# A change to a kernel

A Trainium2 kernel in raw Bass. Each change is traced through the code before it is run; then its result is given, and at the end why.

## The inputs

From the reference program:

~~~python
kernel_name = 'mk_cond_seq_d2_seqx_r8_5b48ae'
~~~

The reference program's inputs, by name, type and shape:

~~~text
x: float32 [32, 128, 128]
cond_1024: float32 [32, 128]
mask_BxSxSx11_ik0: int32 [32, 128, 128, 11]
L0_cond_W_mod: float32 [128, 768]
L0_cond_b_mod: float32 [768]
L0_cond_W_qkv: float32 [128, 3072]
L0_cond_W_out: float32 [1024, 128]
L0_cond_b_out: float32 [128]
L0_cond_W1: float32 [128, 512]
L0_cond_b1: float32 [512]
L0_cond_W2: float32 [512, 128]
L0_cond_b2: float32 [128]
L1_cond_W_self: float32 [128, 256]
L1_cond_b_self: float32 [128]
L1_cond_w_bias: float32 [11]
L1_cond_b_bias: float32 []
L1_cond_Wq: float32 [2, 128, 128]
L1_cond_bq: float32 [2, 128]
L1_cond_Wk: float32 [2, 128, 128]
L1_cond_bk: float32 [2, 128]
L1_cond_Wout: float32 [2, 16, 8, 128]
L1_cond_bout: float32 [2, 128]
~~~

## The kernel

This version passes the check below. Parts that the changes do not touch are left out, as marked.

~~~python
import numpy as np
import concourse.bass as bass
from concourse import mybir
from contextlib import ExitStack
B, T, D = 32, 128, 128
PAIRS = B // 2
HEADS, DH = 16, 64
INNER = HEADS * DH
CHUNKS = INNER // 128
MLP = 512
MCH = MLP // 128
EPS = 1e-5
QSCALE = DH ** -0.5
NG = 20
L = 11
GH, GD = 16, 8
# ... lines 17 to 20 left out
BM = 2 * NG
ROWCH = B * NG // 128
# ... lines 23 to 33 left out
        self.parts = parts
# ... lines 35 to 37 left out
def zero_wait(eng, s, value):
    if not isinstance(value, int) or value > 0:
        eng.wait_ge(s, value)
KEPT = 12
def setup_phase(nc, g, a, ctx):
    def sb(name, shape, dt=F32):
        return ctx.enter_context(nc.sbuf_tensor(name, shape, dt))
    def sem(name):
        return ctx.enter_context(nc.semaphore(name))
# ... lines 47 to 82 left out
    def sync(sp):
# ... lines 84 to 92 left out
        kept = [(g.w_out[:], a["w_out"].rearrange("(c p) f -> p c f", c=CHUNKS)),
                (g.b1T[:], a["b1T"]), (g.w2[:], a["w2"].rearrange("(c p) f -> p c f", c=MCH)),
                (g.gqk_w[:], a["gqkT"]), (g.gqk_b[:], a["gbT"]), (g.gout_w[:], a["w_goutT"]),
# ... lines 96 to 102 left out
        for dst, src in kept:
            sp.dma_start(dst, src).then_inc(g.kept_loaded, 16)
    def gpsimd(pool):
        pool.memset(g.ident[:], 0.0).then_inc(ident_steps, 1)
        pool.wait_ge(ident_steps, 1)
        pool.affine_select(out=g.ident[:], in_=g.ident[:], compare_op=ALU.not_equal, fill=1.0, base=0,
                           pattern=[[-1, 128]], channel_multiplier=1).then_inc(ident_steps, 1)
        small = [(b2T[:], a["b2T"]),
                 (b_gate[:], a["b_mod"][ROW_OF * 128:ROW_OF * 128 + 128].partition_broadcast(B)),
                 (b_out[:], a["b_out"].partition_broadcast(B))]
        for dst, src in small:
            pool.dma_start(dst, src).then_inc(small_loaded, 16)
# ... lines 115 to 119 left out
    def scalar(act):
        act.wait_ge(cond_loaded, 16)
        act.activation(sigT[:], cT[:], ACT.Exp, scale=-1.0).then_inc(sig_exp, 1)
        for n in ORDER:
            act.wait_ge(wqkv_loaded[n], 16)
            cols = slice(n * SPLIT, (n + 1) * SPLIT)
            act.activation(g.wq_hi[:, cols], w_raw[:, cols], ACT.Copy,
                           scale=QSCALE if n < 2 else 1.0).then_inc(hi_ready, 1)
        act.wait_ge(w1_loaded, 16)
        act.activation(g.w1_hi[:], w1_raw[:], ACT.Copy).then_inc(hi_ready, 1)
# ... lines 130 to 136 left out
    def save_columns(dve, part):
        dve.wait_ge(cols_ready, 1)
        dve.wait_ge(b_modT_loaded, 16)
        for n, j in list(enumerate(COL_OF))[part]:
# ... lines 141 to 154 left out
    def split(dve, k):
        n = ORDER[k]
        cols = slice(n * SPLIT, (n + 1) * SPLIT)
# ... lines 158 to 162 left out
    def split_keys(pool):
        cols = slice(ORDER[1] * SPLIT, (ORDER[1] + 1) * SPLIT)
# ... lines 165 to 170 left out
    def multiply_identity(pe, count):
        for n in range(count):
            pe.matmul(g.bank[2][:, 0:128], g.ident[:], g.ident[:], start=True, stop=True)
    def tensor(pe):
        pe.wait_ge(ident_steps, 2)
        multiply_identity(pe, WARM)
        pe.wait_ge(silu_steps, 3)
        pe.wait_ge(wmod_loaded, 16)
        for n, j in enumerate(COL_OF):
            last = pe.matmul(col_ps[:, n, :], w_mod[:, j, :], siluT[:], start=True, stop=True)
        last.then_inc(cols_ready, 1)
# ... lines 182 to 195 left out
def edge_phase(nc, g, ctx):
    def sem(name):
        return ctx.enter_context(nc.semaphore(name))
    TS = T // PAIRS
    CELLS = BM + ROWCH * TS
    raw = g.early[:, 0:CELLS * L].bitcast(I32).rearrange("p (r l) -> p r l", l=L)
    val = g.early[:, CELLS * L:2 * CELLS * L].rearrange("p (r l) -> p r l", l=L)
    off = g.early[:, 0:PAIRS * BM]
# ... lines 204 to 208 left out
    sums_turned = sem("e_sums_turned")
    off_made = sem("e_off_made")
    adj_p = g.adj.rearrange("(i b) t m l -> i b t m l", b=2)
    MAIN = 16
    REST = NG - MAIN
    LOADS = 1 + ROWCH
    def sums_of(i, which):
        at = bass.ds(i * TS, TS) if not isinstance(i, int) else slice(i * TS, i * TS + TS)
        return g.sums[:, which].rearrange("p (j t) -> p j t", j=CELLS // TS)[:, :, at]
    def load(sp, i):
        toks = bass.ds(i * TS, TS) if not isinstance(i, int) else slice(i * TS, i * TS + TS)
        sp.dma_start(raw[:, 0:BM, :].rearrange("p r l -> p (r l)"),
                     adj_p[i][:, :, 0:NG, :].rearrange("b t m l -> t b (m l)")).then_inc(cells_loaded, 16)
        for c in range(ROWCH):
            dst = raw[:, BM + c * TS:BM + c * TS + TS, :].rearrange("p t l -> p (t l)")
            rows = g.adj[8 * c:8 * c + 8, 0:MAIN, toks, :] if c < 4 else g.adj[:, MAIN:NG, toks, :]
# ... lines 225 to 236 left out
    def sum_labels(dve, i):
        dve.wait_ge(cells_weighted, i + 1)
# ... lines 239 to 250 stand in the diff
        dve.tensor_scalar(off, g.sums[:, 0, first], 0.0, NEG, ALU.is_le, ALU.mult).then_inc(off_made, 1)
        dve.wait_ge(off_made, 1)
        dve.scalar_tensor_tensor(out=off, in0=g.sums[:, 1, first], scalar=g.b_bias[:], in1=off,
                                 op0=ALU.add, op1=ALU.add).then_inc(off_made, 1)
        dve.wait_ge(off_made, 2)
        dve.tensor_copy(g.sums[:, 0, first].rearrange("p (i j k) -> p i j k", i=PAIRS, k=TS),
                        off.rearrange("p (j i k) -> p i j k", i=PAIRS, k=TS)).then_inc(g.edges_made, 1)
    def make_turned_bias(dve):
        first = slice(0, PAIRS * BM)
        by_row = lambda t, m: t.rearrange("p (r m) -> p r m", m=m)
        from_rows = lambda bank: [(by_row(bank[:, 0:4 * T], MAIN), slice(0, MAIN)),
                                  (by_row(bank[:, 4 * T:5 * T], REST), slice(MAIN, NG))]
        dve.wait_ge(g.edges_made, 1)
        dve.wait_ge(sums_turned, 1)
        for src, at in from_rows(g.bank[0]):
# ... lines 266 to 271 stand in the diff
                                            op1=ALU.add)
        last.then_inc(g.edges_made, 1)
    return Programs(load=load, wait_raw_free=wait_raw_free, cast=cast, sum_cells=sum_cells, weigh=weigh, sum_labels=sum_labels,
                    turn_sums=turn_sums, make_bias=make_bias,
                    make_turned_bias=make_turned_bias)
def attention_phase(nc, g, ctx, setup, ffn, graph, edges):
    def sb(name, shape, dt=F32):
        return ctx.enter_context(nc.sbuf_tensor(name, shape, dt))
    def sem(name):
        return ctx.enter_context(nc.semaphore(name))
# ... lines 282 to 302 left out
    s_ps = [g.bank[n][:].rearrange("p (e j k) -> p e j k", e=2, j=4) for n in range(2)]
    t_ps = [g.bank[2][:, 512 * n:512 * n + 512] for n in range(2)]
    proj_ps = [g.bank[3][:, 512 * n:512 * n + 512] for n in range(2)]
# ... lines 306 to 319 left out
    gated = sem("gated")
# ... lines 321 to 331 left out
    def in_body(i, k):
        if i < 0:
            return k not in (V1[1], OUT)
        if i == PAIRS:
            return k == OUT
        return k == V1[1] or (i > 0 if k == OUT else i < PAIRS - 1)
# ... lines 338 to 342 left out
    def wait_saved(eng, i, k):
        eng.wait_ge(proj_saved[k % 2], task_count(i, k))
    def wait_bank(eng, i, k):
        zero_wait(eng, proj_saved[k % 2], task_count(i, k) - 1)
    def more(i, k):
        return not isinstance(i, int) or 0 <= i + k < PAIRS
    LAST = PAIRS - 1
    def run_bodies(eng, body, last_body):
        body(0)
        body(1)
        with eng.Fori(2, PAIRS - 2) as i:
            body(i)
        body(PAIRS - 2)
        last_body()
    def load_x(eng, i):
        eng.dma_start(x_in[:], g.x_p[i]).then_inc(x_loaded, 16)
    def load_residual(eng, i):
        for dst, src in ((x_gb, g.x_p[i]), (gate, g.rows_p[i][:, 0, :].partition_broadcast(128)),
                         (gate_b, g.rows_p[i][:, 1, :].partition_broadcast(128))):
            eng.dma_start(dst[:], src).then_inc(residual_loaded, 16)
    def sync(sp):
        def body(i):
            if more(i, 2):
                sp.wait_ge(xhat_ready, i * 2 + 4)
                load_x(sp, i + 2)
            if more(i, -1):
                wait_saved(sp, i, OUT)
                sp.dma_start(g.x1_p[i - 1], x1[:]).then_inc(x1_stored, 16)
                load_residual(sp, i)
            if more(i, 1):
                edges.parts["wait_raw_free"](sp, i + 1)
                edges.parts["load"](sp, i + 1)
# ... lines 375 to 383 left out
        edges.parts["load"](sp, 0)
# ... lines 385 to 387 left out
        run_bodies(sp, body, last_body)
    def gpsimd(pool):
# ... lines 390 to 397 left out
        def normalise(i, unit):
            par = unit % 2
            pool.wait_ge(rsum_ready, i * 4 + (unit + 1))
            for grp in range(2):
                heads = slice(4 * grp, 4 * grp + 4)
# ... lines 403 to 405 left out
        def body(i):
            normalise(i, 1)
            normalise(i, 2)
            if isinstance(i, int) and i == 0:
                pool.wait_ge(g.kept_loaded, KEPT * 16)
            edges.parts["weigh"](pool, i)
            if more(i, -1):
                pool.wait_ge(x1_stored, i * 16)
            add_bias(i)
            normalise(i, 3)
            if more(i, 2):
                rstd_of(i + 2)
            if more(i, 1):
                normalise(i, 4)
# ... lines 420 to 439 left out
    def tensor(pe):
        def turn_x(i):
            pe.wait_ge(xhat_ready, i * 2 + 4)
            wait_bank(pe, i, XT)
            for b in range(2):
                last = pe.transpose(proj_ps[0][:, b * T:b * T + T], xhat[:, b, :], g.ident[:])
            last.then_inc(proj_full[0], 1)
        def project_qk(i, k, parts=(None, None)):
            c = (QK0 + QK1).index(k)
            wait_bank(pe, i, k)
            for which in range(2):
                dst = proj_ps[k % 2][:, which * 256:which * 256 + 256]
                cols = slice(which * INNER + c * 128, which * INNER + c * 128 + 128)
                if parts[which] is not None:
                    setup.parts["wait_high"](pe, parts[which] + 1)
                pe.matmul(dst, g.wq_hi[:, cols], xT_hi[:], start=True, stop=False)
                pe.matmul(dst, g.wq_hi[:, cols], xT_lo[:], start=False, stop=False)
                if parts[which] is not None:
                    pe.wait_ge(g.part_split[parts[which]], 1)
# ... lines 459 to 705 left out
    def vector(dve):
# ... lines 707 to 750 left out
        def residual(i):
# ... lines 752 to 755 left out
            dve.tensor_tensor(out, out, flat(gate), ALU.mult).then_inc(gated, 1)
            dve.wait_ge(gated, i)
            dve.tensor_tensor(flat(x1), out, flat(x_gb), ALU.add).then_inc(proj_saved[1], 1)
        def body(i):
# ... lines 760 to 771 left out
            edges.parts["sum_cells"](dve, i)
# ... lines 773 to 783 left out
            edges.parts["sum_labels"](dve, i)
# ... lines 785 to 802 left out
        def last_body():
# ... lines 804 to 819 left out
            edges.parts["sum_cells"](dve, LAST)
# ... lines 821 to 823 left out
            graph.parts["set_constants"](dve)
            residual(PAIRS)
            edges.parts["sum_labels"](dve, LAST)
# ... lines 827 to 829 left out
        def save_first(k, dst):
            dve.wait_ge(proj_full[k % 2], task_count(-1, k))
            dve.tensor_copy(dst, proj_ps[k % 2]).then_inc(proj_saved[k % 2], 1)
        part = setup.parts
        part["make_silu"](dve)
# ... lines 835 to 838 left out
        part["save_columns"](dve, slice(0, 2))
        part["wait_first_columns"](dve)
        modulate(-1)
        part["split"](dve, 0)
        part["save_columns"](dve, slice(2, 5))
        for k in range(2, 4):
            part["split"](dve, k)
        part["save_rows"](dve)
        part["split"](dve, 4)
# ... lines 848 to 851 left out
        save_first(V0[0], v[:, 0, 0:512])
        part["split"](dve, 5)
        row_max(0, 1)
        save_first(QK1[2], qk[:, (QK0 + QK1).index(QK1[2])].rearrange("p w b t -> p (w b t)"))
        invert_sums(0, 0)
        ln_apply(1)
        save_first(V0[1], v[:, 1, 0:512])
        part["split_w1"](dve)
        run_bodies(dve, body, last_body)
    def store_last_x1(sp):
        wait_saved(sp, PAIRS, OUT)
        sp.dma_start(g.x1_p[PAIRS - 1], x1[:]).then_inc(x1_stored, 16)
    return Programs(sync=sync, gpsimd=gpsimd, tensor=tensor, scalar=scalar, vector=vector,
                    store_last_x1=store_last_x1)
def step_from(s, k):
    return Step(s.half + (s.par + k) // 2, (s.par + k) % 2)
def more(s, k):
    return not isinstance(s.n, int) or 0 <= s.n + k < PAIRS
def at(s, n):
    return isinstance(s.n, int) and s.n == n
def ffn_phase(nc, g, ctx, graph, edges):
    def sb(name, shape, dt=F32):
        return ctx.enter_context(nc.sbuf_tensor(name, shape, dt))
    def sem(name):
        return ctx.enter_context(nc.semaphore(name))
# ... lines 877 to 893 left out
    gatedT = sb("f_gatedT", [128, 2, T])
    table_seen = sb("f_table_seen", [128, 1])
    hid_ps = [g.bank[n][:].rearrange("p (c t) -> p c t", c=MCH) for n in range(2)]
    first_turn_ps, next_turn_ps = g.bank[0][:, 0:2 * T], g.bank[2][:, 0:2 * T]
    back_ps = g.bank[2][:, 512:512 + 2 * D]
    out_ps = [g.bank[3][:, 512 * n:512 * n + 2 * T] for n in range(2)]
    x_loaded, res_loaded = sems("f_x_loaded"), sems("f_res_loaded")
    x2_stored = g.x2_stored
    stats_made = sem("f_stats_made")
    meanvar_made = sem("f_meanvar_made")
    ln_const_set = sem("f_ln_const_set")
# ... lines 905 to 910 left out
    modulated = sem("f_modulated")
    xT_split = sem("f_xT_split")
    hid_full = sem("f_hid_full")
    gelu_done = sem("f_gelu_done")
    out_full = sem("f_out_full")
    gated = sem("f_gated")
# ... lines 917 to 931 stand in the diff
    def sync(sp, store_last_x1=None, first=False):
        def load_x(s):
            sp.dma_start(x_in[:, s.par], g.x1_p[s.n]).then_inc(x_loaded[s.par], 16)
        def body(s):
            if more(s, 4):
                sp.wait_ge(xhat_ready, step_from(s, 2).n * 2 + 2)
                if at(step_from(s, 4), PAIRS - 1):
                    sp.wait_ge(g.x1_stored, PAIRS * 16)
                load_x(step_from(s, 4))
        if first:
            sp.wait_ge(g.x1_stored, 2 * 16)
            load_x(Step(0, 0))
            load_x(Step(0, 1))
            return
# ... lines 946 to 952 stand in the diff
        def rstd_of(s):
            pool.wait_ge(meanvar_made, s.n * 2 + 2)
            pool.tensor_tensor(rstd[:], meanvar[:, :, 1], ln_const[:, 0], ALU.add).then_inc(var_eps, 1)
            pool.wait_ge(var_eps, s.n + 1)
            pool.tensor_tensor(rstd[:], rstd[:], ln_const[:, 1], ALU.pow).then_inc(rstd_made, 1)
        def store(s):
            pool.wait_ge(x2_ready, s.n + 1)
            pool.dma_start(g.x2_p[s.n], x2[:, s.par]).then_inc(x2_stored[s.par], 16)
# ... lines 961 to 966 stand in the diff
                    if at(s, PAIRS - 1):
                        pool.wait_ge(g.x1_stored, PAIRS * 16)
                    load_res(s)
        if part == "second":
            rstd_of(Step(0, 1))
            return
        if part == "first":
            pool.memset(ln_const[:, 0], EPS).then_inc(ln_const_set, 1)
            pool.memset(ln_const[:, 1], -0.5).then_inc(ln_const_set, 1)
            pool.wait_ge(ln_const_set, 2)
            rstd_of(Step(0, 0))
            return
# ... lines 979 to 985 stand in the diff
            zero_wait(pe, modulated, s.n)
            for b in range(2):
                last = pe.transpose(turn_ps(s)[:, b * T:b * T + T], xhat[:, b, :], g.ident[:])
            last.then_inc(turned, 1)
        def hidden(s, first):
            if first == 0:
                pe.wait_ge(xT_split, s.n * 2 + 2)
            for c in range(first, first + 2):
                dst, cols = hid_ps[s.par][:, c, :], slice(c * 128, c * 128 + 128)
# ... lines 995 to 998 left out
        def output(s):
            pe.wait_ge(gelu_done, s.n * 4 + 4)
            zero_wait(pe, gated, s.n - 1)
            for c in range(MCH):
                last = pe.matmul(out_ps[s.par], g.w2[:, c, :], hT[:, s.par, c, :],
                                 start=(c == 0), stop=(c == MCH - 1))
            last.then_inc(out_full, 1)
        def turn_back(s):
            pe.wait_ge(gated, s.n + 1)
            zero_wait(pe, x2_ready, s.n)
            for b in range(2):
# ... lines 1010 to 1039 stand in the diff
    def scalar(act, first=False):
        def gelu(s, first):
            act.wait_ge(hid_full, s.n * 2 + (first // 2 + 1))
            for c in range(first, first + 2):
                act.activation(hT[:, s.par, c, :], hid_ps[s.par][:, c, :], ACT.Gelu,
                               bias=g.b1T[:, c:c + 1]).then_inc(gelu_done, 1)
        def modulate(s):
# ... lines 1047 to 1052 left out
            last.then_inc(modulated, 1)
        def gate(s):
# ... lines 1055 to 1057 left out
            for b in range(2):
                last = act.activation(gatedT[:, b, :], out_ps[s.par][:, b * T:b * T + T], ACT.Identity,
# ... lines 1060 to 1065 stand in the diff
                modulate(step_from(s, 1))
# ... lines 1067 to 1079 stand in the diff
            for b in range(2):
                dve.bn_stats(stats[:, b, :], x_in[:, s.par, b, :]).then_inc(stats_made, 1)
            dve.wait_ge(stats_made, s.n * 2 + 2)
# ... lines 1083 to 1090 left out
        def copy_cols(dst, s, ready):
            at = bass.ds(s.n * 2, 2) if not isinstance(s.n, int) else slice(2 * s.n, 2 * s.n + 2)
            dve.tensor_copy(dst[:, s.par], g.modT[:, at, :]).then_inc(ready, 1)
        def split(s):
            flat = xT[:].rearrange("p b t -> p (b t)")
            dve.wait_ge(modulated, s.n + 1)
# ... lines 1097 to 1100 left out
        def residual(s):
            flat = lambda t: t[:, s.par].rearrange("p b f -> p (b f)")
            dve.wait_ge(res_loaded[s.par], s.half * 16 + 16)
            zero_wait(dve, x2_stored[s.par], s.half * 16)
            dve.wait_ge(turned_back, s.n + 1)
            dve.tensor_tensor(flat(x2), back_ps, flat(x_res), ALU.add).then_inc(x2_ready, 1)
        def sum_rows(s):
            at = bass.ds(s.n * 2, 2) if not isinstance(s.n, int) else slice(2 * s.n, 2 * s.n + 2)
            dve.wait_ge(x2_ready, s.n + 1)
            dve.reduce_sum(g.row_sums[:, at], x2[:, s.par], AX.X).then_inc(g.rows_summed, 1)
        def body(s):
            if more(s, 2) and not at(s, -1):
                moments(step_from(s, 2))
            if more(s, 1) and not at(s, -1):
# ... lines 1115 to 1120 stand in the diff
                split(step_from(s, 1))
            if more(s, -2):
# ... lines 1123 to 1128 stand in the diff
        if part == "normalise":
            normalise(Step(0, 0))
            copy_cols(mod_cols, Step(0, 0), mod_cols_ready)
            moments(Step(0, 1))
            return
        if part == "split":
# ... lines 1135 to 1141 stand in the diff
                    turn_first=lambda pe: tensor(pe, True), modulate_first=lambda act: scalar(act, True),
                    split_first=lambda dve: vector(dve, "split"), moments_first=lambda dve: vector(dve, "moments"),
                    normalise_first=lambda dve: vector(dve, "normalise"),
                    load_gelu=lambda act: load_table(act, ACT.Gelu, tables_loaded))
def graph_phase(nc, g, ctx, edges):
    def sb(name, shape, dt=F32):
        return ctx.enter_context(nc.sbuf_tensor(name, shape, dt))
    def sem(name):
        return ctx.enter_context(nc.semaphore(name))
    def sems(name):
        return [sem(f"{name}{n}") for n in range(2)]
    HC = 128 // NG
    KC = HC * NG
    GCH = -(-GH // HC)
    HM = GH * NG
# ... lines 1157 to 1168 left out
    kT = sb("g_kT", [128, 2, 2, NG])
    kvT6 = sb("g_kvT6", [128, 2, 2, HC, NG])
    k_block = sb("g_k_block", [128, 2, 2, 2, GH, NG])
    v_mask = sb("g_v_mask", [KC, GH, GD])
    v_block = sb("g_v_block", [KC, 2, 2, 2, GH, GW])
    w = sb("g_w", [128, 2, 2, GH, NG])
    w_max = sb("g_w_max", [128, 2, 2 * GH])
    wT = sb("g_wT", [KC, 2, GCH, T])
    r_sum = sb("g_r_sum", [128, 2, 2, GH])
    o = sb("g_o", [128, 2, 2, 2, GH * GD])
    o_sum = sb("g_o_sum", [128, 2, D])
# ... lines 1180 to 1188 stand in the diff
    x_loaded, res_loaded, q_row_loaded = sems("g_x_loaded"), sems("g_res_loaded"), sems("g_q_row_loaded")
    y_stored = sems("g_y_stored")
# ... lines 1191 to 1196 left out
    q_full, q_saved = sem("g_q_full"), sem("g_q_saved")
    k_full, k_saved = sem("g_k_full"), sem("g_k_saved")
# ... lines 1199 to 1213 left out
    consts_set = sem("g_consts_set")
    mask_steps = sem("g_mask_steps")
    def run_bodies(eng, body):
        for n in range(-1, 4):
            body(Step(n // 2, n % 2))
        with eng.Fori(2, PAIRS // 2 - 2) as r:
            body(Step(r, 0))
# ... lines 1221 to 1226 stand in the diff
    first_step = Step(-1, 0)
    def bias_at(s, b):
        at = s.n * BM + b * NG
        return slice(at, at + NG) if isinstance(s.n, int) else bass.ds(at, NG)
    def mask_values(pool):
# ... lines 1232 to 1234 left out
        for c in range(GCH):
            heads = min(HC, GH - c * HC)
            part = v_mask[:, c * HC:c * HC + heads, :]
            for base, mult, step_h in ((0, 1, -NG), (NG - 1, -1, NG)):
                pool.affine_select(out=part, in_=part, compare_op=ALU.is_ge, fill=0.0, base=base,
# ... lines 1240 to 1243 left out
    def set_constants(dve):
        dve.wait_ge(g.kept_loaded, KEPT * 16)
        dve.wait_ge(mask_steps, 1 + 2 * GCH)
# ... lines 1247 to 1253 left out
        dve.tensor_tensor(b_gsum[:], b_gsum[:], g.b_self[:], ALU.add).then_inc(consts_set, 1)
    def sync(sp):
# ... lines 1256 to 1260 left out
            sp.dma_start(x_res[:, s.par], g.x2_p[s.n]).then_inc(res_loaded[s.par], 16)
        def store(s):
# ... lines 1263 to 1268 stand in the diff
                load(step_from(s, 4))
            if more(s, -1):
                store(step_from(s, -1))
                if more(s, 1):
                    load_res(step_from(s, 1))
        for n in range(2):
            sp.wait_ge(g.x2_stored[n], 16)
# ... lines 1276 to 1288 stand in the diff
            pool.tensor_tensor(k_block[:, s.par, b], g.blockmask[:].rearrange("p (h m) -> p h m", h=GH).unsqueeze(1)
                               .broadcast_to([128, 2, GH, NG]),
                               kT[:, :, b, :].unsqueeze(2).broadcast_to([128, 2, GH, NG]),
                               ALU.mult).then_inc(k_block_ready, 1)
        def sum_outputs(s):
            pool.wait_ge(o_ready, unit_count(s, 1))
            pool.tensor_tensor(o_sum[:], o[:, s.par, :, 0, :], o[:, s.par, :, 1, :],
                               ALU.add).then_inc(o_added, 1)
            pool.wait_ge(o_added, s.n * 2 + 1)
            pool.tensor_tensor(o_sum[:], o_sum[:], self_b[:, s.par], ALU.add).then_inc(o_added, 1)
        def add_output_bias(s):
            zero_wait(pool, o_added, s.n * 2 - 2)
            pool.wait_ge(self_saved, s.n + 1)
            pool.tensor_tensor(self_b[:, s.par], self_nat[:, s.par],
                               b_gsum[:].unsqueeze(1).broadcast_to([128, 2, D]), ALU.add).then_inc(self_b_ready, 1)
        def body(s):
            if more(s, -1):
                sum_outputs(step_from(s, -1))
            if more(s, 1):
                add_output_bias(step_from(s, 1))
# ... lines 1309 to 1321 stand in the diff
        def self_features(s):
            pe.wait_ge(xT_saved, s.n + 1)
            zero_wait(pe, q_saved, s.n)
            for b in range(2):
                last = pe.matmul(turns_ps[:, b * D:b * D + D], xT[:, b * T:b * T + T], g.w_self[:, 0, :],
                                 start=True, stop=True)
            last.then_inc(self_full, 1)
        def turn_self(s):
            pe.wait_ge(self_saved, s.n + 1)
            for b in range(2):
                last = pe.transpose(turns_ps[:, b * T:b * T + T], self_nat[:, s.par, b, :], g.ident[:])
            last.then_inc(selfT_full, 1)
        def keys(s):
# ... lines 1335 to 1345 stand in the diff
                                 selfT[:].rearrange("p b t -> p (b t)"), start=True, stop=True)
            last.then_inc(q_full, 1)
# ... lines 1348 to 1352 left out
        def affinity(s, b):
            if b == 0:
                pe.wait_ge(q_saved, s.n + 1)
# ... lines 1356 to 1361 left out
        def turn_w(s, b):
            pe.wait_ge(exp_done, unit_count(s, b))
            if b == 0 and more(s, 1):
                pe.wait_ge(k_saved, s.n + 2)
            for d in range(2):
                zero_wait(pe, wT_saved[d], unit_count(s, b) - 1)
                flat = w[:, b, d].rearrange("p h m -> p (h m)")
                for c in range(GCH):
                    rows = min(KC, HM - c * KC)
                    last = pe.transpose(wT_ps[d][0:rows, c * T:c * T + T], flat[:, c * KC:c * KC + rows],
                                        g.ident[:])
                last.then_inc(wT_full[d], 1)
        def weights_v(s, b):
            pe.wait_ge(v_saved, unit_count(s, b))
            for d in range(2):
                pe.wait_ge(wT_saved[d], unit_count(s, b))
                for c in range(GCH):
                    rows = min(KC, HM - c * KC)
                    heads = slice(c * HC, c * HC + rows // NG)
                    last = pe.matmul(out_ps[:, d, heads, :].rearrange("p h v -> p (h v)"),
# ... lines 1382 to 1385 left out
        def body(s):
            here, nxt, second = more(s, 0), more(s, 1), more(s, 2)
            if here:
                turn_w(s, 0)
                values(s, 0)
            if nxt:
                affinity(step_from(s, 1), 0)
            if second and not at(s, -2):
                self_features(step_from(s, 2))
            if here:
                weights_v(s, 0)
            if second and not at(s, -2):
                turn_self(step_from(s, 2))
            if here:
                turn_w(s, 1)
            if more(s, 3):
                turn_x(step_from(s, 3))
            if here:
                values(s, 1)
            if nxt:
                affinity(step_from(s, 1), 1)
            if second:
                keys(step_from(s, 2))
                queries(step_from(s, 2))
            if here:
                weights_v(s, 1)
        if part == "turn":
            turn_x(zero)
            return
# ... lines 1415 to 1426 stand in the diff
        def save_selfT(s):
            act.wait_ge(selfT_full, s.n + 1)
            zero_wait(act, kv6_ready, s.n)
            act.activation(selfT[:].rearrange("p b t -> p (b t)"), turns_ps[:, 0:2 * T], ACT.Identity,
                           bias=g.b_selfT[:]).then_inc(selfT_saved, 1)
        def copy_keys(s):
            act.wait_ge(selfT_saved, s.n + 1)
            zero_wait(act, v_full, unit_count(step_from(s, -2), 1))
            act.activation(kvT6[:, s.par], selfT[:, :, 0:NG].unsqueeze(2).broadcast_to([128, 2, HC, NG]),
                           ACT.Copy).then_inc(kv6_ready, 1)
        def save_q(s):
            act.wait_ge(q_full, s.n + 1)
            for d in range(2):
                last = act.activation(qT[:, d].rearrange("p b t -> p (b t)"), turns_ps[:, d * 2 * T:d * 2 * T + 2 * T],
                                      ACT.Identity, bias=q_bias[:, d:d + 1], scale=GSCALE)
            last.then_inc(q_saved, 1)
        def save_k(s):
# ... lines 1444 to 1450 stand in the diff
            act.wait_ge(shifted, unit_count(s, b))
            flat = w[:, b].rearrange("p d h m -> p (d h m)")
            act.activation(flat, flat, ACT.Exp).then_inc(exp_done, 1)
        def save_wT(s, b):
            for d in range(2):
                act.wait_ge(wT_full[d], unit_count(s, b))
                full_rows = HM // KC
                act.activation(wT[:, d, 0:full_rows, :].rearrange("p c t -> p (c t)"),
                               wT_ps[d][0:KC, 0:full_rows * T], ACT.Copy)
                rest = HM - full_rows * KC
                act.activation(wT[0:rest, d, full_rows, :], wT_ps[d][0:rest, full_rows * T:GCH * T],
                               ACT.Copy).then_inc(wT_saved[d], 1)
        def body(s):
            here, nxt, second = more(s, 0), more(s, 1), more(s, 2)
            if here:
                save_wT(s, 0)
                weights(s, 1)
            if second and not at(s, -2):
                save_selfT(step_from(s, 2))
            if here:
                save_wT(s, 1)
            if more(s, 3):
                save_xT(step_from(s, 3))
            if nxt:
                weights(step_from(s, 1), 0)
            if second:
# ... lines 1477 to 1488 stand in the diff
            at = bass.ds(s.n * 2, 2) if not isinstance(s.n, int) else slice(2 * s.n, 2 * s.n + 2)
            dve.wait_ge(g.rows_summed, s.n + 1)
            dve.tensor_scalar(nonzero[:], g.row_sums[:, at], 0.0, None, ALU.not_equal).then_inc(nonzero_ready, 1)
        def save_self(s):
# ... lines 1493 to 1496 left out
            for b in range(2):
                last = dve.scalar_tensor_tensor(out=self_nat[:, s.par, b, :], in0=q_row[:, s.par, b, :],
                                                scalar=nonzero[:, b:b + 1], in1=turns_ps[:, b * D:b * D + D],
# ... lines 1500 to 1505 left out
        def add_bias(s, b):
            dve.wait_ge(aff_full, unit_count(s, b))
            dve.tensor_tensor(aff_ps[b], aff_ps[b],
                              g.sums[:, :, bias_at(s, b)].unsqueeze(2)
                              .broadcast_to([128, 2, GH, NG]),
# ... lines 1511 to 1515 left out
        def shift_scores(s, b):
            dve.wait_ge(max_ready, unit_count(s, b))
            dve.tensor_tensor(w[:, b], aff_ps[b], by_head(w_max[:, b]).unsqueeze(3).broadcast_to([128, 2, GH, NG]),
                              ALU.subtract).then_inc(shifted, 1)
        def invert_sums(s, b):
            dve.wait_ge(out_full, unit_count(s, b))
            dve.reciprocal(r_sum[:, b], out_ps[:, :, :, GD]).then_inc(r_sum_ready, 1)
        def save_out(s, b):
            dve.wait_ge(r_sum_ready, unit_count(s, b))
            dve.tensor_tensor(o[:, s.par, b].rearrange("p d (h v) -> p d h v", h=GH), out_ps[:, :, :, 0:GD],
# ... lines 1526 to 1534 left out
        def body(s):
            here, nxt, second = more(s, 0), more(s, 1), more(s, 2)
            if here:
                add_bias(s, 1)
            if more(s, -1):
                invert_sums(step_from(s, -1), 1)
                save_out(step_from(s, -1), 1)
            if here:
                row_max(s, 1)
                save_v(s, 0)
                shift_scores(s, 1)
            if second and not at(s, -2):
                save_self(step_from(s, 2))
            if nxt:
                add_bias(step_from(s, 1), 0)
            if here:
                invert_sums(s, 0)
                save_out(s, 0)
            if nxt:
                row_max(step_from(s, 1), 0)
            if here:
                save_v(s, 1)
            if nxt:
                shift_scores(step_from(s, 1), 0)
            if more(s, -1):
                finish(step_from(s, -1))
            if more(s, 3):
# ... lines 1562 to 1578 stand in the diff
            return ctx.enter_context(nc.sbuf_tensor(name, shape, dt))
        g = Kept()
        g.rows_d = nc.dram_tensor("rows_scratch", (B, ROWS, D), F32, kind="Internal").ap()
# ... lines 1582 to 1588 left out
        g.ident = sb("ident", [128, 128])
# ... lines 1590 to 1602 left out
        g.gqk_w = sb("gqk_w", [128, 4, D])
# ... lines 1604 to 1608 left out
        g.blockmask = sb("blockmask", [128, GH * NG])
# ... lines 1610 to 1614 left out
        g.x2_stored = [ctx.enter_context(nc.semaphore(f"x2_stored{n}")) for n in range(2)]
        g.early = sb("early", [128, 3 * INNER])
        g.sums = sb("edge_sums", [128, 2, PAIRS * BM + ROWCH * T])
        g.edges_made = ctx.enter_context(nc.semaphore("edges_made"))
        g.wide = sb("wide", [128, CHUNKS * 2 * 2 * T])
        g.bank = [ctx.enter_context(nc.psum_tensor(f"banks{n}", [128, 1024], F32)) for n in range(4)]
        setup = setup_phase(nc, g, a, ctx)
        edges = edge_phase(nc, g, ctx)
        graph = graph_phase(nc, g, ctx, edges)
        ffn = ffn_phase(nc, g, ctx, graph, edges)
        attention = attention_phase(nc, g, ctx, setup, ffn, graph, edges)
        with nc.Block() as block:
            @block.sync
            def _(sp):
                attention.sync(sp)
                ffn.sync(sp, attention.parts["store_last_x1"])
                graph.sync(sp)
            @block.gpsimd
            def _(pool):
                attention.gpsimd(pool)
                ffn.gpsimd(pool)
                graph.gpsimd(pool)
            @block.tensor
            def _(pe):
                attention.tensor(pe)
                ffn.tensor(pe)
                graph.tensor(pe)
            @block.scalar
            def _(act):
                attention.scalar(act)
                ffn.scalar(act)
                graph.scalar(act)
            @block.vector
            def _(dve):
                attention.vector(dve)
                ffn.vector(dve)
                graph.vector(dve)
def kernel(**inputs):
# ... lines 1653 to 1660 left out
    laid = {
# ... lines 1662 to 1672 left out
        "blockmask": _np.kron(_np.eye(GH), _np.ones((GD, NG))).astype(_np.float32),
# ... lines 1674 to 1684 left out
~~~

## The check

Each version is built for the chip and then run in the instruction-level simulator with its race detector on. The run must end, and the outputs must be finite and agree with the reference within bounds. A version can fail by a data race, a semaphore race, a deadlock, NaN or inf, wrong values, a read of memory that it has not written, or a refusal by the build. The simulator fills memory that was never written with NaN and refuses most reads of bytes that still belong to an earlier tile.

## Change 1, to the kernel above

~~~diff
--- before.py
+++ after.py
@@ -239,12 +239,11 @@
         dve.reduce_sum(sums_of(i, 1), val.rearrange("p (j k) l -> p j k l", k=TS), AX.X).then_inc(labels_summed, 1)
     def wait_raw_free(sp, i):
         sp.wait_ge(cells_cast, i)
-    def turn_sums(pe):
+    def turn_sums(pe, which):
         pe.wait_ge(labels_summed, PAIRS)
-        for which in range(2):
-            for c in range(ROWCH):
-                last = pe.transpose(g.bank[which][:, c * T:c * T + T],
-                                    g.sums[:, which, PAIRS * BM + c * T:PAIRS * BM + c * T + T], g.ident[:])
+        for c in range(ROWCH):
+            last = pe.transpose(g.bank[which][:, c * T:c * T + T],
+                                g.sums[:, which, PAIRS * BM + c * T:PAIRS * BM + c * T + T], g.ident[:])
         last.then_inc(sums_turned, 1)
     def make_bias(dve):
         first = slice(0, PAIRS * BM)
@@ -266,6 +265,7 @@
             last = dve.tensor_scalar(by_row(off, NG)[:, :, at], src, 0.0, NEG, ALU.is_le, ALU.mult)
         last.then_inc(off_made, 1)
         dve.wait_ge(off_made, 3)
+        dve.wait_ge(sums_turned, 2)
         for src, at in from_rows(g.bank[1]):
             last = dve.scalar_tensor_tensor(out=by_row(g.sums[:, 1, first], NG)[:, :, at], in0=src,
                                             scalar=g.b_bias[:], in1=by_row(off, NG)[:, :, at], op0=ALU.add,
@@ -917,15 +917,13 @@
     turned_back = sem("f_turned_back")
     x2_ready = sem("f_x2_ready")
     tables_loaded = sem("f_tables_loaded")
-    def run_bodies(eng, body, start_graph, start=0):
+    def run_bodies(eng, body, start=0):
         for n in range(start, 4):
             body(Step(n // 2, n % 2))
         with eng.Fori(2, PAIRS // 2 - 3) as r:
             body(Step(r, 0))
             body(Step(r, 1))
         for n in range(PAIRS - 6, PAIRS + 2):
-            if n == PAIRS + 1 and start_graph:
-                start_graph(eng)
             body(Step(n // 2, n % 2))
     def turn_ps(s):
         return first_turn_ps if at(s, 0) else next_turn_ps
@@ -946,7 +944,7 @@
         sp.wait_ge(g.x1_stored, (PAIRS - 1) * 16)
         body(Step(-1, 0))
         store_last_x1(sp)
-        run_bodies(sp, body, None, start=-1)
+        run_bodies(sp, body, start=-1)
     def gpsimd(pool, part=None):
         def load_res(s):
             pool.dma_start(x_res[:, s.par], g.x1_p[s.n]).then_inc(res_loaded[s.par], 16)
@@ -961,6 +959,8 @@
         def body(s):
             if more(s, 2) and not at(s, -1):
                 rstd_of(step_from(s, 2))
+            if at(s, PAIRS):
+                graph.parts["keys_first"](pool)
             if more(s, -2):
                 store(step_from(s, -2))
                 if more(s, 0):
@@ -979,7 +979,7 @@
         pool.wait_ge(g.x1_stored, (PAIRS - 1) * 16)
         load_res(Step(0, 0))
         load_res(Step(0, 1))
-        run_bodies(pool, body, None)
+        run_bodies(pool, body)
     def tensor(pe, first=False):
         def turn(s):
             pe.wait_ge(xhat_ready, s.n * 2 + 2)
@@ -1010,30 +1010,38 @@
                 last = pe.transpose(back_ps[:, b * D:b * D + D], gatedT[:, b, :], g.ident[:])
             last.then_inc(turned_back, 1)
         def body(s):
+            if at(s, PAIRS - 1):
+                pe.wait_ge(modulated, PAIRS)
+                graph.parts["turn_first"](pe)
             if more(s, 0):
                 hidden(s, 0)
+            if at(s, PAIRS - 1):
+                graph.parts["features_first"](pe)
             if more(s, 1):
                 turn(step_from(s, 1))
             if more(s, 0):
                 hidden(s, 2)
             if at(s, PAIRS):
+                pe.wait_ge(x2_ready, PAIRS - 2)
+                graph.parts["project_first"](pe)
+                pe.wait_ge(gelu_done, PAIRS * 4)
+                edges.parts["turn_sums"](pe, 1)
                 output(step_from(s, -1))
+                graph.parts["wait_keys_first"](pe)
                 turn_back(step_from(s, -2))
                 return
             if more(s, -2):
                 turn_back(step_from(s, -2))
+            if at(s, PAIRS - 1):
+                pe.wait_ge(gelu_done, (PAIRS - 1) * 4)
+                edges.parts["turn_sums"](pe, 0)
+                graph.parts["turn_self_first"](pe)
             if more(s, -1):
                 output(step_from(s, -1))
         if first:
             turn(Step(0, 0))
             return
-        def start_graph(pe):
-            pe.wait_ge(gated, PAIRS - 1)
-            graph.parts["turn_first"](pe)
-            pe.wait_ge(gelu_done, PAIRS * 4)
-            edges.parts["turn_sums"](pe)
-            graph.parts["features_first"](pe)
-        run_bodies(pe, body, start_graph)
+        run_bodies(pe, body)
     def load_table(act, func, inc):
         act.wait_ge(g.kept_loaded, KEPT * 16)
         act.activation(table_seen[:], g.b1T[:, 0:1], func).then_inc(inc, 1)
@@ -1060,6 +1068,8 @@
                                       scale=gate_cols[:, s.par, b, 4:5], bias=gate_cols[:, s.par, b, 5:6])
             last.then_inc(gated, 1)
         def body(s):
+            if at(s, PAIRS - 1):
+                graph.parts["save_first"](act)
             if more(s, 0):
                 gelu(s, 0)
             if more(s, 1):
@@ -1067,13 +1077,17 @@
             if more(s, 0):
                 gelu(s, 2)
             if at(s, PAIRS - 1):
-                load_table(act, ACT.Exp, tables_loaded)
+                graph.parts["save_self_first"](act)
+            if at(s, PAIRS):
+                graph.parts["save_projected_first"](act)
             if more(s, -1):
                 gate(step_from(s, -1))
+            if at(s, PAIRS):
+                load_table(act, ACT.Exp, tables_loaded)
         if first:
             modulate(Step(0, 0))
             return
-        run_bodies(act, body, graph.parts["save_first"])
+        run_bodies(act, body)
     def vector(dve, part=None):
         def moments(s):
             dve.wait_ge(x_loaded[s.par], s.half * 16 + 16)
@@ -1115,6 +1129,10 @@
                 copy_cols(mod_cols, step_from(s, 1), mod_cols_ready)
             if more(s, -1):
                 copy_cols(gate_cols, step_from(s, -1), gate_cols_ready)
+            if at(s, PAIRS - 1):
+                graph.parts["self_first"](dve)
+            if at(s, PAIRS):
+                edges.parts["make_turned_bias"](dve)
             if more(s, -2):
                 residual(step_from(s, -2))
             if more(s, 1):
@@ -1123,6 +1141,8 @@
                 sum_rows(step_from(s, -2))
             if more(s, 2):
                 normalise(step_from(s, 2))
+            if at(s, PAIRS - 6):
+                edges.parts["make_bias"](dve)
         if part == "moments":
             moments(Step(0, 0))
             return
@@ -1135,7 +1155,7 @@
             split(Step(0, 0))
             normalise(Step(0, 1))
             return
-        run_bodies(dve, body, graph.parts["self_first"])
+        run_bodies(dve, body)
     return Programs(sync=sync, gpsimd=gpsimd, tensor=tensor, scalar=scalar, vector=vector,
                     rstd_first=lambda pool: gpsimd(pool, "first"), rstd_second=lambda pool: gpsimd(pool, "second"),
                     load_first=lambda sp: sync(sp, first=True),
@@ -1180,9 +1200,9 @@
     y = sb("g_y", [128, 2, 2, D])
     aff_ps = [g.bank[n][:].rearrange("p (d c) -> p d c", d=2)[:, :, 0:HM]
               .rearrange("p d (h m) -> p d h m", h=GH) for n in range(2)]
-    wT_ps = [g.bank[2][:, 512 * n:512 * n + GCH * T] for n in range(2)]
-    k_ps = g.bank[2][:, GCH * T:GCH * T + 2 * BM]
-    turns_ps = g.bank[3][:, 0:512]
+    wT_ps = [g.bank[3][:, 0:GCH * T], g.bank[2][:, 512:512 + GCH * T]]
+    first_k_ps, next_k_ps = g.bank[2][:, 768:768 + 2 * BM], g.bank[3][:, GCH * T:GCH * T + 2 * BM]
+    turns_ps = g.bank[2][:, 0:512]
     vo_ps = g.bank[3][:, 512:1024]
     v_ps = vo_ps[0:KC, 0:2 * GH * GD].rearrange("p (d h v) -> p d h v", d=2, h=GH)
     out_ps = vo_ps[:, 0:2 * GH * GW].rearrange("p (d h v) -> p d h v", d=2, h=GH)
@@ -1221,6 +1241,8 @@
             body(Step(r, 1))
         for n in range(PAIRS - 4, PAIRS + 1):
             body(Step(n // 2, n % 2))
+    def k_ps(s):
+        return first_k_ps if at(s, 0) else next_k_ps
     def unit_count(s, b):
         return s.n * 2 + (b + 1)
     zero = Step(0, 0)
@@ -1263,6 +1285,11 @@
             sp.wait_ge(y_ready, s.n + 1)
             sp.dma_start(g.out_p[s.n], y[:, s.par]).then_inc(y_stored[s.par], 16)
         def body(s):
+            if at(s, -1):
+                sp.wait_ge(g.x2_stored[1], 2 * 16)
+            if at(s, 0):
+                for n in range(2):
+                    sp.wait_ge(g.x2_stored[n], PAIRS // 2 * 16)
             if more(s, 4):
                 done = step_from(s, 2)
                 sp.wait_ge(self_saved, done.n + 1)
@@ -1276,13 +1303,12 @@
             load(Step(0, n))
         for n in range(2):
             load_res(Step(0, n))
-        for n in range(2):
-            sp.wait_ge(g.x2_stored[n], PAIRS // 2 * 16)
+        sp.wait_ge(g.x2_stored[0], 2 * 16)
         body(first_step)
         run_bodies(sp, body)
         for n in range(2):
             sp.wait_ge(y_stored[n], PAIRS // 2 * 16)
-    def gpsimd(pool):
+    def gpsimd(pool, first=False):
         def block_keys(s, b):
             if b == 0:
                 pool.wait_ge(k_saved, s.n + 1)
@@ -1309,13 +1335,17 @@
             if more(s, 2):
                 block_keys(step_from(s, 2), 0)
                 block_keys(step_from(s, 2), 1)
-        pool.wait_ge(consts_set, 1)
-        body(first_step)
+        if first:
+            pool.wait_ge(consts_set, 1)
+            body(first_step)
+            return
         run_bodies(pool, body)
     def tensor(pe, part=None):
         def turn_x(s):
             pe.wait_ge(x_loaded[s.par], s.half * 16 + 16)
             zero_wait(pe, selfT_saved, s.n)
+            if at(s, 1):
+                pe.wait_ge(q_saved, 1)
             for b in range(2):
                 last = pe.transpose(turns_ps[:, b * T:b * T + T], x_in[:, s.par, b, :], g.ident[:])
             last.then_inc(xT_full, 1)
@@ -1335,11 +1365,11 @@
             pe.wait_ge(selfT_saved, s.n + 1)
             zero_wait(pe, wT_saved[0], unit_count(step_from(s, -2), 1))
             for d in range(2):
-                last = pe.matmul(k_ps[:, d * BM:d * BM + BM], g.gqk_w[:, 2 + d, :],
+                last = pe.matmul(k_ps(s)[:, d * BM:d * BM + BM], g.gqk_w[:, 2 + d, :],
                                  selfT[:, :, 0:NG], start=True, stop=True)
             last.then_inc(k_full, 1)
         def queries(s):
-            if more(s, 1):
+            if more(s, 1) and not at(s, 0):
                 pe.wait_ge(xT_saved, s.n + 2)
             for d in range(2):
                 last = pe.matmul(turns_ps[:, d * 2 * T:d * 2 * T + 2 * T], g.gqk_w[:, d, :],
@@ -1415,12 +1445,18 @@
         if part == "features":
             self_features(zero)
             return
-        turn_self(zero)
-        pe.wait_ge(consts_set, 1)
-        body(first_step)
+        if part == "self":
+            turn_self(zero)
+            return
+        if part == "project":
+            pe.wait_ge(consts_set, 1)
+            keys(zero)
+            queries(zero)
+            return
+        turn_x(step_from(zero, 1))
         pe.wait_ge(g.edges_made, 2)
         run_bodies(pe, body)
-    def scalar(act, first=False):
+    def scalar(act, part=None):
         def save_xT(s):
             act.wait_ge(xT_full, s.n + 1)
             act.activation(xT[:], turns_ps[:, 0:2 * T], ACT.Copy).then_inc(xT_saved, 1)
@@ -1444,7 +1480,7 @@
             zero_wait(act, k_block_ready, s.n * 2)
             act.wait_ge(k_full, s.n + 1)
             for d in range(2):
-                last = act.activation(kT[:, d].rearrange("p b m -> p (b m)"), k_ps[:, d * BM:d * BM + BM],
+                last = act.activation(kT[:, d].rearrange("p b m -> p (b m)"), k_ps(s)[:, d * BM:d * BM + BM],
                                       ACT.Identity, bias=g.gqk_b[:, 2 + d:3 + d])
             last.then_inc(k_saved, 1)
         def weights(s, b):
@@ -1477,12 +1513,19 @@
                 save_k(step_from(s, 2))
                 save_q(step_from(s, 2))
                 copy_keys(step_from(s, 2))
-        if first:
+        if part == "turn":
             save_xT(zero)
             return
-        save_selfT(zero)
-        act.wait_ge(consts_set, 1)
-        body(first_step)
+        if part == "self":
+            save_selfT(zero)
+            return
+        if part == "project":
+            act.wait_ge(consts_set, 1)
+            save_k(zero)
+            save_q(zero)
+            copy_keys(zero)
+            return
+        save_xT(step_from(zero, 1))
         run_bodies(act, body)
     def vector(dve, first=False):
         def find_nonzero(s):
@@ -1562,17 +1605,19 @@
                 find_nonzero(step_from(s, 3))
         if first:
             find_nonzero(zero)
-            edges.parts["make_bias"](dve)
             save_self(zero)
-            edges.parts["make_turned_bias"](dve)
             return
         dve.wait_ge(g.edges_made, 2)
-        body(first_step)
+        find_nonzero(step_from(zero, 1))
         run_bodies(dve, body)
     return Programs(sync=sync, gpsimd=gpsimd, tensor=tensor, scalar=scalar, vector=vector, mask_values=mask_values,
                     set_constants=set_constants,
                     turn_first=lambda pe: tensor(pe, "turn"), features_first=lambda pe: tensor(pe, "features"),
-                    save_first=lambda act: scalar(act, True), self_first=lambda dve: vector(dve, True))
+                    turn_self_first=lambda pe: tensor(pe, "self"), project_first=lambda pe: tensor(pe, "project"),
+                    wait_keys_first=lambda pe: pe.wait_ge(k_saved, 1),
+                    save_first=lambda act: scalar(act, "turn"), save_self_first=lambda act: scalar(act, "self"),
+                    save_projected_first=lambda act: scalar(act, "project"),
+                    keys_first=lambda pool: gpsimd(pool, True), self_first=lambda dve: vector(dve, True))
 def build(nc, a):
     with ExitStack() as ctx:
         def sb(name, shape, dt=F32):
~~~

### Trace

**Step 1, hunks in order.**
- `turn_sums(pe, which)`: one half per call, into `bank[0]` or `bank[1]`, and `sums_turned` is incremented twice.
- `make_turned_bias`: adds `wait_ge(sums_turned, 2)` before `bank[1]` is read.
- FFN `run_bodies` loses `start_graph`. The sync and pool calls follow, and pool body 16 gains `keys_first`.
- FFN PE body 15: `turn_first`, `features_first`, `turn_sums(0)`, `turn_self_first`. Body 16: `project_first`, `turn_sums(1)`, `wait_keys_first`.
- FFN ACT: `save_first` and `save_self_first` in body 15. In body 16, `save_projected_first`, and the Exp table load after `gate(15)`.
- FFN DVE: `make_bias` in body 10, `self_first` in body 15, `make_turned_bias` in body 16.
- Graph PSUM: `wT_ps[0]` goes to `bank[3][0:384]`, later keys to `bank[3][384:464]`, first keys to `bank[2][768:848]`, `turns_ps` to `bank[2][0:512]`.
- Graph sync: staged `x2_stored` waits. PE, ACT and DVE replace the old `body(first_step)` with its parts.

**Step 2, geometry.** Each `g.bank[n]` has 1024 fp32, so two 2 KiB PSUM banks, called na and nb here. FFN uses 0a/0b for even `hid_ps`, 1a/1b for odd, 2a for `next_turn_ps`, 2b for `back_ps`, 3a/3b for `out_ps`. HC=6, GCH=3, GCH*T=384, BM=40. Keys end at 848 in 2b and 464 in 3a, so none crosses a bank.

**Step 3, PE body 15, bank 2a.** Does the graph turn collide with ACT reading `next_turn_ps`? `pe.wait_ge(modulated, PAIRS)` needs `modulate(15)`, issued in ACT body 14, which closes it. `turn_x(0)` writes 2a and ACT `save_xT` reads it. `self_features(0)` waits `xT_saved` 1 before overwriting. DVE `save_self` reads 2a, and `turn_self` waits `self_saved` 1. ACT `save_selfT` reads 2a, and `queries(0)` comes after the `selfT_saved` 1 wait in `keys(0)`. Meanwhile PE `turn_back(13)` touches 2b and `hidden` touches 1a/1b, which are other banks.

**Step 4, `turn_sums`.** Half 0 writes 0a/0b columns 0:640 after `gelu_done` ≥ 60. Each pair increments four times, so `gelu(14)`, the last reader of `hid_ps[0]`, is finished. Half 1 waits 64, which covers `gelu(15)` on `bank[1]`. DVE reads `bank[0]` at `sums_turned` 1 and `bank[1]` at 2. Both increments come from PE, whose matmuls complete in program order, so the value 1 always means half 0. The Trainium skill's TensorE page states that order. Transposes of half 1 read `g.sums` from column 640 on, while the bias writes 0:640, so the SBUF ranges are disjoint.

**Step 5, bank 2b in body 16.** PE waits `x2_ready` ≥ 14, so `residual(13)` has read `back_ps`. Then `keys(0)` writes 2b. ACT `save_k` reads 2b while PE goes on to `output(15)` in 3b. `turn_back(14)` would write 2b, and `wait_keys_first` holds it until `k_saved` 1. DVE's `residual(14)` read follows `turned_back` 15, hence also follows `save_k`. This satisfies the PSUM page's per-bank rule. `save_q` may still read 2a during `turn_back`, a different bank.

**Step 6, is there a cycle?**
- Body 15: ACT `save_xT` waits for PE `turn_x(0)`. PE needs `modulated` 16 from ACT body 14 and x loaded by sync. FFN sync only waits for early `xhat_ready` values, x1 stores and, in `store_last_x1`, attention's last `proj_saved`, then graph sync needs x2 stores 0 and 1.
- PE `hidden(15,0)` waits `xT_split` 32 from DVE body 14. DVE `self_first` needs `self_full`, issued before `turn_back(13)`. PE `turn_back(13)` needs gate 13 and residual 12, both in body 14.
- PE `turn_self` waits for `save_self`. ACT `save_selfT` precedes gate 14. PE issues `turn_self` before `output(14)`, whose waits are `gelu_done` 60 and `gated` 13.
- Body 16: PE `project` needs `residual(13)` (DVE body 15) and `selfT_saved` (ACT body 15). ACT waits for keys and queries, already issued. PE waits `k_saved` after `output(15)`; ACT reaches `save_k` before gate 15. DVE waits `sums_turned` 2, issued before the `k_saved` wait. Pool waits `k_saved` 1, then stores 14 after `x2_ready` 15.
- Body 17: `turn_back(15)` needs `gated` 16 and `x2_ready` 15, both obtainable. Every chain ends.

**Step 7, entry to the graph.** The old `body(first_step)` had n = 2*(-1) = -2. It did `turn_x(1)`, `keys(0)`, `queries(0)` on PE, `save_xT(1)` plus projections on ACT, `find_nonzero(1)` on DVE, and `block_keys(0)` on pool. All are still issued once. `turn_x(1)` now follows `queries(0)` in 2a. Its new `q_saved` 1 wait protects `save_q`. Since that order is reversed, `queries(0)` must not wait `xT_saved` 2, and `not at(s, 0)` removes that wait. `xT` is overwritten only after `xT_full` 2, past the features matmuls.

**Step 8, later trips.** Body -1: `self_features(1)` waits `xT_saved` 2 and `q_saved` 1. `turn_x(2)` waits `selfT_saved` 2, and `queries(1)` waits `xT_saved` 3. `keys(1)` writes 3a, last read by `gate(14)`; `selfT_saved` 2 is later on ACT, which is strict FIFO. In loop trip r=2, `at(s,0)` is false, so writer and reader both choose `next_k_ps`. That shares 3a with `wT_ps[0]`: keys n+2 wait `wT_saved[0]` for unit (n,1), and `turn_w(n+1,0)` waits `k_saved` n+3 while another pair follows. In the last trip there is no next key. The first `wT_ps[1]` write in 2b follows `exp_done`, fed by DVE after `residual(15)`. `affinity(0,0)` overwrites `bank[0]` only after `edges_made` 2.

**Step 9, DRAM loads.** Can sync load x2 before it is stored? Load 2 follows `x2_stored[0]` 32, load 3 follows `x2_stored[1]` 32, and load 4 follows 128 on both. Could store 4 help reach 32? `residual(4)` itself waits `x2_stored[0]` ≥ 32, so store 4 is not in flight then. The DMA page's warning about sharing a semaphore between transfers in flight is met. `self_saved` 1 and 2 guard the reused input slots.

**Step 10, early bias.** `make_bias` at n=10 is in the unrolled range 10..17 and runs once. `off` occupies `g.early[:, 0:640]`, over old raw cells; the edge work ended in attention. `off_made` runs 1, 2, then 3. Whether any FFN or graph tensor lies in `g.early` or `g.wide` is in omitted lines; no printed line shows such a clash. The accumulator-free DVE operands are unchanged in kind.

**Step 11, constants and table.** `consts_set` is waited on by PE, ACT and pool before first use. Exp is loaded after `gate(15)`; Identity and Copy need no special set by the ScalarE page, and the first Exp use is later in the graph.

**Step 12, weighing.** No fault was found in the printed lines. The riskiest access is the first key product in 2b beside `back_ps`, closed by `pe.wait_ge(x2_ready, PAIRS - 2)` before it and `wait_keys_first` after it. The remaining doubt is unseen aliasing of early-written buffers. The forecast is a pass.

Verdict before the run: it passes the check (chance of passing: 84 in 100).

### Result

The version passed the check. It also gave the right result on a Trainium2 chip.

## Why change 1 passed

A near version failed with a data race:

~~~text
PsumBankConflict: PSUM bank conflict (core 0): DVE READ(banks2) and the earlier PE WRITE(banks2) both use PSUM bank 5, partitions 0-31, and nothing orders them: the earlier instruction is PE instruction #3129 and engine DVE is only synchronized with PE instructions through #3119.
Prior Instruction I-2514 :  PE Matmult out=[dt.float32@banks2_set+896:[[1024, 128], [1, 128]]] in=[dt.float32@ident_set:[[128, 128], [1, 128]], dt.float32@edge_sums_set+2432:[[2560, 128], [1, 128]]] start_tensor_calc=True stop_tensor_calc=True is_transpose=True tile_size=(128, 128) tile_position=(0, 0)  update:S[e_sums_turned]++1
[cut]
~~~

From that version to this one (the hunks that bear on the fault; 11 others are left out):

~~~diff
--- before.py
+++ after.py
@@ -240,14 +240,9 @@
     def wait_raw_free(sp, i):
         sp.wait_ge(cells_cast, i)
-    def turned_chunk(which, c):
-        if c < ROWCH - 1:
-            return g.bank[0][:, which * 512 + c * T:which * 512 + c * T + T]
-        return g.bank[2][:, 768 + which * T:768 + which * T + T]
-    def turn_sums(pe):
+    def turn_sums(pe, which):
         pe.wait_ge(labels_summed, PAIRS)
-        for which in range(2):
-            for c in range(ROWCH):
-                last = pe.transpose(turned_chunk(which, c),
-                                    g.sums[:, which, PAIRS * BM + c * T:PAIRS * BM + c * T + T], g.ident[:])
+        for c in range(ROWCH):
+            last = pe.transpose(g.bank[which][:, c * T:c * T + T],
+                                g.sums[:, which, PAIRS * BM + c * T:PAIRS * BM + c * T + T], g.ident[:])
         last.then_inc(sums_turned, 1)
     def make_bias(dve):
@@ -263,13 +258,14 @@
         first = slice(0, PAIRS * BM)
         by_row = lambda t, m: t.rearrange("p (r m) -> p r m", m=m)
-        from_rows = lambda which: [(by_row(g.bank[0][:, which * 512:which * 512 + 4 * T], MAIN), slice(0, MAIN)),
-                                   (by_row(turned_chunk(which, ROWCH - 1), REST), slice(MAIN, NG))]
+        from_rows = lambda bank: [(by_row(bank[:, 0:4 * T], MAIN), slice(0, MAIN)),
+                                  (by_row(bank[:, 4 * T:5 * T], REST), slice(MAIN, NG))]
         dve.wait_ge(g.edges_made, 1)
         dve.wait_ge(sums_turned, 1)
-        for src, at in from_rows(0):
+        for src, at in from_rows(g.bank[0]):
             last = dve.tensor_scalar(by_row(off, NG)[:, :, at], src, 0.0, NEG, ALU.is_le, ALU.mult)
         last.then_inc(off_made, 1)
         dve.wait_ge(off_made, 3)
-        for src, at in from_rows(1):
+        dve.wait_ge(sums_turned, 2)
+        for src, at in from_rows(g.bank[1]):
             last = dve.scalar_tensor_tensor(out=by_row(g.sums[:, 1, first], NG)[:, :, at], in0=src,
                                             scalar=g.b_bias[:], in1=by_row(off, NG)[:, :, at], op0=ALU.add,
@@ -1026,6 +1023,10 @@
                 hidden(s, 2)
             if at(s, PAIRS):
+                pe.wait_ge(x2_ready, PAIRS - 2)
                 graph.parts["project_first"](pe)
+                pe.wait_ge(gelu_done, PAIRS * 4)
+                edges.parts["turn_sums"](pe, 1)
                 output(step_from(s, -1))
+                graph.parts["wait_keys_first"](pe)
                 turn_back(step_from(s, -2))
                 return
@@ -1034,5 +1035,5 @@
             if at(s, PAIRS - 1):
                 pe.wait_ge(gelu_done, (PAIRS - 1) * 4)
-                edges.parts["turn_sums"](pe)
+                edges.parts["turn_sums"](pe, 0)
                 graph.parts["turn_self_first"](pe)
             if more(s, -1):
~~~

The tightest place is bank 2b, columns 512 to 1023 of `g.bank[2]`. DVE reads `back_ps` there in `residual`, and the first keys go into `g.bank[2][:, 768:768 + 2 * BM]`.

In the near version, `turned_chunk` put the last chunk of each half at columns 768 and 896 of `g.bank[2]`, inside 2b, and body 15 issued all ten transposes right after `turn_back(13)`. The printed waits before them, on `gelu_done` and `labels_summed`, order nothing against the reads of `back_ps` in `residual(13)`. The message names the write at `banks2_set+896`, from edge sums offset 2432 = 1280 + 640 + 512, which is half 1, chunk 4. DVE was ordered only through PE #3119, ten instructions before #3129. The DVE read is likely `residual(13)`.

This version sends the sums to `g.bank[which][:, c * T:c * T + T]`, so they leave 2b. Half 0 waits for `gelu_done` 60 and half 1 for 64, the last readers of `hid_ps`. The keys that do enter 2b come after `pe.wait_ge(x2_ready, PAIRS - 2)`, so `residual(13)` is done. `wait_keys_first` then holds `turn_back(14)` until `save_k` has read them.

The rule, from the message and the PSUM page, is that two engines must be ordered per bank and quadrant, even at disjoint columns.

The trace in hindsight. Step 5 decided it: 14 on `x2_ready` covers `residual(13)`, and `k_saved` 1 covers `save_k`. Step 4 closes the sums: pairs 0 to 14 give 60 increments of `gelu_done` and pair 15 brings 64. Step 10 left a doubt about tensors in `g.early` and `g.wide` whose lines are left out; the simulator pass shows no harmful overlap there in its run, and the chip run separately gave the right result. The trace also rested on left-out lines for some waits, such as the one of `save_self` on `self_full`. Without either guard of step 5, the same kind of bank conflict would be likely: not run.

To carry over. When PSUM work of a next phase is moved up among the current phase's bodies, list for each 2 KiB bank every other engine's last access and find the wait before the new write, then the wait before the old user returns, even where the columns are disjoint.
